# A change to a kernel

A Trainium2 kernel in raw Bass. Each change is traced through the code before it is run; then its result is given, and at the end why.

## The inputs

The reference program's inputs, by name, type and shape:

~~~text
L0_attn_x: float32 [16, 1024, 256]
L0_attn_Wq: float32 [128, 128]
L0_attn_Wk: float32 [128, 128]
L0_attn_Wv: float32 [128, 128]
L0_attn_Wo: float32 [256, 128]
L0_attn_bo: float32 [256]
L0_ffn_cn_w1: float32 [256, 256]
L0_ffn_cn_b1: float32 [256]
L0_ffn_cn_w2: float32 [256, 128]
L0_ffn_cn_b2: float32 [128]
L0_ffn_cn_w3: float32 [128, 64]
L0_ffn_cn_b3: float32 [64]
L0_ffn_cn_w4: float32 [64, 1]
L0_ffn_cn_b4: float32 [1]
L0_ffn_gc_w1: float32 [256, 128]
L0_ffn_gc_b1: float32 [128]
L0_ffn_gc_w2: float32 [128, 64]
L0_ffn_gc_b2: float32 [64]
L0_ffn_gc_w3: float32 [64, 1]
L0_ffn_gc_b3: float32 [1]
L0_ffn_adaptive_range: float32 [1]
~~~

## The kernel

This version passes the check below. Parts that the changes do not touch are left out, as marked.

~~~python
import itertools
from contextlib import ExitStack
import concourse.bass as bass
from concourse import mybir
F32 = mybir.dt.float32
BF16 = mybir.dt.bfloat16
ACT = mybir.ActivationFunctionType
ALU = mybir.AluOpType
AX = mybir.AxisListType
P = 128
BANK = 512
EPS = 1e-5
# ... lines 13 to 16 left out
NT = 8
NH = 2
TPH = 4
# ... lines 20 to 24 left out
ROWS = DH * len(TERMS)
MROWS = 3
SUM_PARTS = 2
SUM_ROWS = H * SUM_PARTS
LAID = 16 * (2 * H + NH)
LAY_AFTER = 6
LAYERS = ((1, 0, 0), (1, 0, 1), (2, 0, 0), (1, 1, 0), (3, 0, 0), (1, 1, 1), (4, 0, 0), (2, 1, 0), (3, 1, 0), (4, 1, 0))
CYCLE = len(LAYERS)
BEATS = 3 * CYCLE
# ... lines 34 to 43 left out
RING = 3
SPARE = 2
# ... lines 46 to 55 stand in the diff
GLOBAL = (0, 3, 5)
TWIST0, UPDATE0, TWIST1, UPDATE1 = 6, 7, 9, 10
SHIFT = 30
# ... lines 59 to 65 stand in the diff
    HP = H // 2
    SCALE = 1.0 / float(E // H) ** 0.5
    MU = 2 * 2 * TPH
    assert (S, E, D // H) == (1024, 256, DH)
    x_dram = a["x"].rearrange("n (p t) e -> n p t e", p=P)
    out_dram = a["out"].rearrange("n (p t) e -> n p t e", p=P)
    with ExitStack() as ctx:
        def sb(name, shape, dt=F32):
            return ctx.enter_context(nc.sbuf_tensor(name, shape, dt))
        def sem(name):
            return ctx.enter_context(nc.semaphore(name))
# ... lines 77 to 79 left out
        x_in = sb("x_in", [P, NT, E])
        x_sb = sb("x_sb", [P, NT, E])
# ... lines 82 to 85 left out
        couple = sb("couple", [P, 4, BANK])
# ... lines 87 to 92 left out
        y_sb = sb("y_sb", [P, NT, E])
        proj_sb = [sb(f"proj{h}", [P, BANK])[:, :] for h in range(2)]
        rest_sb = [sb(f"rest{h}", [P, BANK])[:, :] for h in range(2)]
        state = sb("state", [P, 2, 2, S])
# ... lines 97 to 105 left out
        b4, gb3, ar = sb("b4", [P, 1]), sb("gb3", [P, 1]), sb("ar", [P, 1])
        b4_half, gb3_half = sb("b4_half", [P, 1]), sb("gb3_half", [P, 1])
        ones = sb("ones", [P, P])
        ident = sb("ident", [P, P])
        sign = sb("sign", [P, 1])
        tenth = sb("tenth", [P, 1])
        ar_token = sb("ar_token", [P, 1])
        ar_global = sb("ar_global", [P, 1])
        shift = [sb(f"shift{k}", [P, 1]) for k in range(2)]
        warm = sb("warm", [P, 1])
        max_parts = sb("max_parts", [P, 2, 2, MU])
        max_all = sb("max_all", [P, MU])
        max_rest = sb("max_rest", [P, MU])
# ... lines 119 to 128 stand in the diff
        hg1, hg2, tg = sb("hg1", [P, 1]), sb("hg2", [D // 2, 1]), sb("tg", [P, 1])
# ... lines 130 to 135 stand in the diff
        heads_laid, sums_laid = sem("heads_laid"), [sem(f"sums_laid{h}") for h in range(NH)]
        scores_done, pv_done = sem("scores_done"), sem("pv_done")
        max_done = [sem(f"max_done{i}") for i in range(2)]
# ... lines 139 to 166 stand in the diff
            "p (j n) -> p j n", j=4)]
        ones_rows = lambda side: k_rows[64 * side + 32:64 * side + 64, :, :, :].rearrange(
            "p s h n -> p (s h n)").bitcast(F32)
        def valid(b):
            return 0 <= b < N
# ... lines 172 to 197 left out
        def bank_of(evacuated, count):
            return banks[place[evacuated.name, count]]
        def track(b):
            return (1, 0) if b == N - 1 else (0, b)
# ... lines 202 to 207 left out
        def layer_end(b, cycle, l):
# ... lines 209 to 214 stand in the diff
            def max_units(done, upto):
# ... lines 216 to 299 left out
            load(gb3[:, :], a["gb3"].partition_broadcast(P))
# ... lines 301 to 309 stand in the diff
            def ending():
                b = N - 1
                lay_heads(b, GROUPS - 1)
                e.wait_ge(norm_act[2], 4 * b)
# ... lines 314 to 331 stand in the diff
                    if valid(b) and n and n % NT == 0:
                        lay_heads(b, n // NT - 1)
                if b == N - 1:
                    ending()
                    break
                for j in range(BEATS):
# ... lines 338 to 344 left out
                    if valid(b) and j == 0:
                        if b:
                            e.wait_ge(norm_act[2], 4 * b)
                            e.wait_ge(mid_stored, 16 * b)
                        e.dma_start(x_sb[:, :, :], x_dram[b]).then_inc(x_loaded, 16)
# ... lines 350 to 355 stand in the diff
        def tensor_program(e):
# ... lines 357 to 371 left out
            def misc_bank(evacuated, count):
                return ring_bank(evacuated, count, REST)
# ... lines 374 to 440 left out
            def turn_state(b, i):
                h, f = i // 2, i % 2
                if f == 0:
                    e.wait_ge(norm_act[2], 4 * b + 2 * h + 2)
                ps = misc_bank(state_ready, 4 * b + i + 1)
                for t in range(h * TPH, (h + 1) * TPH):
# ... lines 447 to 464 stand in the diff
                    ps = misc_bank(g_act, 3 * b + 1)
                    for k in range(2):
                        m = e.matmul(ps[:, 0:1], g1[:, k, :], mean_g[:, k:k + 1], start=(k == 0), stop=(k == 1))
                    m.then_inc(g_done, 1)
                if beat == GLOBAL[1]:
                    e.wait_ge(g_act, 3 * b + 1)
                    ps = misc_bank(g_act, 3 * b + 2)
                    e.matmul(ps[0:D // 2, 0:1], g2[:, :], hg1[:, :], start=True, stop=True).then_inc(g_done, 1)
# ... lines 473 to 510 left out
            def ending():
# ... lines 512 to 514 left out
                for j in range(END_BEATS + 1):
                    for two, at in ((b - 1, j), (b, j - SHIFT)):
                        if 0 <= at < BEATS:
                            cycle, beat = divmod(at, CYCLE)
                            coupling(two, cycle, beat)
# ... lines 520 to 535 stand in the diff
            for h in range(NH):
# ... lines 537 to 545 left out
            for b in range(-1, N):
# ... lines 547 to 570 left out
                for j in range(BEATS):
# ... lines 572 to 578 left out
                    if valid(b + 2):
                        if j in TURN_X:
                            turn_x(b + 2, TURN_X.index(j))
                        if j in PROJECT_QK:
                            i = PROJECT_QK.index(j)
# ... lines 584 to 591 stand in the diff
                                project_out(b, i)
                        if j in STATE:
                            turn_state(b, STATE.index(j))
# ... lines 595 to 597 left out
        def scalar_program(e):
# ... lines 599 to 613 left out
            def normalize(i, dst, src, first, last):
                for t in range(first, last):
                    m = e.activation(dst(t), src(t), ACT.Identity, bias=offset[i][:, t:t + 1],
                                     scale=rstd[i][:, t:t + 1])
                m.then_inc(norm_act[i], 1)
# ... lines 619 to 643 left out
            def take_v(b, h):
# ... lines 645 to 647 left out
                e.activation(v_sb[:, b % 2, h * TPH:(h + 1) * TPH, :, 0:DH],
                             bank_of(v_ready, 2 * b + h + 1).rearrange("p (t h d) -> p t h d", t=TPH, h=H),
                             ACT.Copy).then_inc(v_ready, 1)
            def take_state(b, i):
                h, f = i // 2, i % 2
# ... lines 653 to 669 stand in the diff
                    e.activation(hg1[:, :], bank_of(g_act, 3 * b + 1)[:, 0:1], ACT.Gelu, bias=gb1[:, 0:1]).then_inc(g_act, 1)
                if beat == GLOBAL[1]:
                    e.wait_ge(g_done, 3 * b + 2)
                    e.activation(hg2[:, :], bank_of(g_act, 3 * b + 2)[0:D // 2, 0:1], ACT.Gelu, bias=gb2[:, 0:1]).then_inc(g_act, 1)
                if beat == GLOBAL[2]:
                    e.wait_ge(g_done, 3 * b + 3)
                    if b:
                        e.wait_ge(shift_ready, b)
# ... lines 678 to 687 left out
            def layer_out(b, cycle, l):
# ... lines 689 to 692 left out
                if layer == 1:
                    e.activation(hidden[k][:, 0, 2 * c + m, :], ps, ACT.Gelu, bias=b1[:, m:m + 1]).then_inc(hid_done[k], 1)
                if layer == 2:
                    e.activation(hidden[k][:, 1, c, :], ps, ACT.Gelu, bias=b2[:, 0:1]).then_inc(hid_done[k], 1)
                if layer == 3:
                    e.activation(hidden[k][:, 1, 2 + c, 0:HALF], ps[:, 0:HALF], ACT.Gelu,
                                 bias=b3[:, 0:1]).then_inc(hid_done[k], 1)
                if layer == 4:
                    if cycle:
# ... lines 702 to 709 stand in the diff
                        e.activation(couples[k][:, c, HALF:BANK], layer_bank(b, l, 1)[:, 0:HALF], ACT.Tanh,
                                     bias=b4_half[:, 0:1], scale=0.5).then_inc(hid_done[k], 1)
# ... lines 712 to 718 stand in the diff
                normalize(0, lambda t: x_in[:, t, 0:D], lambda t: x_in[:, t, 0:D], 2 * i, 2 * i + 2)
# ... lines 720 to 731 left out
            def ending():
                b = N - 1
                for j in range(END_BEATS + 1):
                    for two, at in ((b - 1, j), (b, j - SHIFT)):
                        if 0 <= at < BEATS:
                            cycle, beat = divmod(at, CYCLE)
                            layer_out(two, cycle, beat)
# ... lines 739 to 761 stand in the diff
                for n in range(STEPS):
# ... lines 763 to 772 left out
                for j in range(BEATS):
# ... lines 774 to 780 left out
                    if valid(b + 2):
                        for i in range(4):
                            if j == NORM0[i]:
                                if i == 0:
                                    e.wait_ge(rstd_done[0], b + 3)
# ... lines 786 to 791 left out
                        if j in SPLIT:
                            i = SPLIT.index(j)
# ... lines 794 to 807 stand in the diff
                                if i == 0:
                                    e.wait_ge(rstd_done[1], b + 1)
                                normalize(1, lambda t: y_sb[:, t, :], lambda t: y_sb[:, t, :], 2 * i, 2 * i + 2)
                            if j == NORM2[i]:
                                if i == 0:
                                    e.wait_ge(rstd_done[2], b + 1)
# ... lines 814 to 816 left out
        def vector_program(e):
# ... lines 818 to 836 left out
            def row_stats(i, src, first, last):
                for t in range(first, last):
                    m = e.bn_stats(stats[i][:, t, :], src(t))
                if last == NT:
                    m.then_inc(stats_done[i], 1)
            def row_moments(i, b):
                e.wait_ge(stats_done[i], b + 1)
                if b:
                    e.wait_ge(norm_act[i], 4 * b)
                for t in range(NT):
                    m = e.bn_aggr(moments[i][:, t, :], stats[i][:, t, :])
                m.then_inc(moments_done[i], 1)
# ... lines 849 to 862 left out
            def divide(b, h):
                half = feat_h[:, h * BANK:(h + 1) * BANK]
                e.wait_ge(sums_laid[h], 16 * SUM_PARTS * (b + 1))
                e.tensor_tensor(half, half, sums_h[:, h * BANK:(h + 1) * BANK], ALU.mult).then_inc(divided, 1)
            def twist(b, cycle, c):
                k, before = track(b)
                at = 4 * before + 2 * cycle + c
# ... lines 870 to 877 stand in the diff
                k, before = track(b)
                at = 4 * before + 2 * cycle + c
                half = state[:, b % 2, 1, c * BANK:(c + 1) * BANK]
                e.wait_ge(twist_a_done[k], at + 1)
                e.wait_ge(twist_b_done[k], at + 1)
                e.tensor_tensor(half, half, couples[k][:, 3, :], ALU.subtract).then_inc(state_b_done[k], 1)
            def mean(b):
                e.wait_ge(state_ready, 4 * (b + 1))
                e.tensor_tensor(mean_g[:, :], sums[:, :, 0], sums[:, :, 1], ALU.add).then_inc(mean_done, 1)
                e.wait_ge(mean_done, 2 * b + 1)
                e.tensor_scalar(mean_g[:, :], mean_g[:, :], 1.0 / S, None, ALU.mult).then_inc(mean_done, 1)
            def cycles(b, j, last):
                for at in range(last):
                    if j == CYCLE * at + TWIST0:
                        twist(b, at, 0)
                    if j == CYCLE * at + UPDATE0:
                        update(b, at, 0)
                    if j == CYCLE * at + TWIST1:
# ... lines 896 to 906 stand in the diff
                e.tensor_tensor(y_sb[:, rows, :], bank_of(y_taken, 4 * b + i + 1).rearrange("p (u e) -> p u e", u=2),
                                bo[:, :].unsqueeze(1).to_broadcast([P, 2, E]), ALU.add).then_inc(y_taken, 1)
            def stats_y(b, i):
                e.wait_ge(y_taken, 4 * b + i + 1)
                row_stats(1, lambda t: y_sb[:, t, :], 2 * i, 2 * i + 2)
                if i == 3:
# ... lines 913 to 920 stand in the diff
                    m = e.tensor_scalar(dst(t), src(t), rstd[i][:, t:t + 1], offset[i][:, t:t + 1], ALU.mult, ALU.add)
                return m
# ... lines 923 to 941 left out
            def ending():
                b = N - 1
                for j in range(END_BEATS + 1):
# ... lines 945 to 950 left out
                    for h in range(NH):
# ... lines 952 to 985 stand in the diff
            e.memset(max_wide[:, MROWS * MU:P], 0.0)
# ... lines 987 to 998 left out
            for b in range(-1, N):
                if b == -1:
# ... lines 1001 to 1003 left out
                    e.tensor_scalar(g3_all[:, :], ones[0:D // 2, :], g3[:, 0:1], None, ALU.mult)
                    e.tensor_scalar(b4_half[:, :], b4[:, :], 0.5, None, ALU.mult)
# ... lines 1006 to 1011 stand in the diff
                    upto = units_in_step(b, n, 2)
# ... lines 1013 to 1017 left out
                for j in range(BEATS):
                    if valid(b - 1) and j == 0:
                        mean(b - 1)
                    if valid(b + 2) and j in STATS0:
                        i = STATS0.index(j)
                        if i == 0:
                            e.wait_ge(x_in_loaded, 16 * (b + 2))
# ... lines 1025 to 1032 stand in the diff
                        for h in range(NH):
                            if j == DIVIDE[h]:
# ... lines 1035 to 1048 left out
        def gpsimd_program(e):
            taken = [0]
            def finished(instruction):
                taken[0] += 1
                instruction.then_inc(pool_step, 1)
                e.wait_ge(pool_step, taken[0])
# ... lines 1055 to 1068 left out
            def row_rstd(i, b):
                e.wait_ge(moments_done[i], b + 1)
                finished(e.tensor_scalar(rstd[i][:, :], moments[i][:, :, 1], EPS, None, ALU.add))
                finished(e.tensor_tensor(rstd[i][:, :], rstd[i][:, :], minus_half[:, :], ALU.pow))
                finished(e.tensor_scalar(offset[i][:, :], moments[i][:, :, 0], -1.0, None, ALU.mult))
                e.tensor_tensor(offset[i][:, :], offset[i][:, :], rstd[i][:, :], ALU.mult).then_inc(rstd_done[i], 1)
# ... lines 1075 to 1100 left out
            def twist(b, cycle, c):
                k, before = track(b)
                at = 4 * before + 2 * cycle + c
# ... lines 1104 to 1111 stand in the diff
                k, before = track(b)
                at = 4 * before + 2 * cycle + c
                half = state[:, b % 2, 0, c * BANK:(c + 1) * BANK]
                e.wait_ge(twist_a_done[k], at + 1)
                e.wait_ge(twist_b_done[k], at + 1)
                e.tensor_tensor(half, half, couples[k][:, 2, :], ALU.add).then_inc(state_a_done[k], 1)
            def cycles(b, j, last):
                for at in range(last):
                    if j == CYCLE * at + TWIST0:
                        twist(b, at, 0)
                    if j == CYCLE * at + UPDATE0:
                        update(b, at, 0)
                    if j == CYCLE * at + TWIST1:
                        twist(b, at, 1)
                    if j == CYCLE * at + UPDATE1:
                        update(b, at, 1)
            def make_shift(b):
                k, before = track(b)
# ... lines 1130 to 1156 stand in the diff
                    if j == GLOBAL[2]:
# ... lines 1158 to 1189 stand in the diff
                            pattern=[[-1, P]], channel_multiplier=1).then_inc(const_pool, 1)
# ... lines 1191 to 1199 left out
            for b in range(-1, N):
                for n in range(STEPS):
# ... lines 1202 to 1209 stand in the diff
                for j in range(BEATS):
# ... lines 1211 to 1218 stand in the diff
                            row_rstd(0, b + 2)
# ... lines 1220 to 1222 left out
                        if j in PROJECT_QK:
                            i = PROJECT_QK.index(j)
                            split_rest(b + 2, i // 2, i % 2)
# ... lines 1226 to 1236 stand in the diff
                        if j in ADD1:
                            add_rows(b, ADD1.index(j))
# ... lines 1239 to 1286 left out
~~~

## The check

Each version is built for the chip and then run in the instruction-level simulator with its race detector on. The run must end, and the outputs must be finite and agree with the reference within bounds. A version can fail by a data race, a semaphore race, a deadlock, NaN or inf, wrong values, a read of memory that it has not written, or a refusal by the build. The simulator fills memory that was never written with NaN and refuses most reads of bytes that still belong to an earlier tile. The race detector takes semaphore waits and drains, with what follows from them, as order. Queue order serves between TensorE's matmuls and transposes, except in the row-tile case below; on another engine it does not order a compute instruction's write after an earlier compute instruction's read, whatever the distance. It also counts as data races, when nothing orders them, two engines on one PSUM bank and 32-partition quadrant, reads included; two matmuls from different row tiles of one tiling mode into one bank and quadrant; and two Pool instructions in which different Q7 cores both read or both write the same 16 partitions, the cores being counted from each operand's start partition. A wait on an engine's compute instruction covers its earlier compute instructions. Most reads of SBUF or PSUM bytes last written under another tensor's name are refused, padding included.

## Change 1, to the kernel above

~~~diff
--- before.py
+++ after.py
@@ -46,10 +46,12 @@
 REST = 2
 LEAD = 112
 LEAD0 = 60
-LAST_BEAT, LAST_STEP = 27, 1
+RELOAD = 12
+LAY_COUPLING = (8, 11)
+FACTORS, WHOLE, CROSS, KEEP = 2, tuple(range(5, 13)), (13, 14, 15, 16), 18
+STORE, LOAD = 32, 40
 STATS0, ROOT0, NORM0, TURN_X = (0, 1, 2, 3), 3, (5, 6, 7, 8), (8, 9)
 PROJECT_QK, SPLIT, PROJECT_V = (17, 18, 23, 24), (20, 21, 26, 27), (22, 29)
-BACK, STATS3, ROOT3, NORM3, ADD_OUT = (8, 9, 10, 11), (10, 11, 12, 13), 14, (16, 17, 20, 24), 26
 INVERT, DIVIDE, WO, STATS1, ROOT1 = 2, (4, 5), (5, 5, 6, 6), (6, 6, 7, 7), 7
 NORM1, ADD1, STATS2, ROOT2 = (10, 11, 12, 13), (11, 12, 13, 15), (14, 16, 17, 18), 19
 NORM2, STATE = (21, 22, 23, 24), (26, 27, 28, 29)
@@ -59,7 +61,7 @@
 END_BEATS = SHIFT + BEATS
 END_DIVIDE, END_WO, END_Y, END_ROOT1 = (5, 6), (5, 5, 7, 7), (5, 5, 7, 7), 8
 END_NORM1, END_ROOT2, END_NORM2, END_STATE = (14, 14, 15, 16), 18, (20, 20, 21, 21), (24, 25, 26, 27)
-END_BACK, END_STATS3, END_ROOT3, END_NORM3, END_OUT = (32, 32, 34, 34), (33, 34, 34, 35), 38, (40, 41, 42, 43), 42
+END_KEEP, END_FACTORS, END_WHOLE, END_CROSS = 24, 32, 33, 35
 def attention_ffn_program(nc, a):
     N, S, E = a["x"].shape
     D = E // 2
@@ -119,10 +121,17 @@
         max_wide = sb("max_wide", [P, P], BF16)
         max_split = max_wide[:, 0:MROWS * MU].rearrange("p (s j q) -> p s j q", s=2 * 2, j=MROWS)
         max_rows = sb("max_rows", [P, 1, P], BF16)
-        stats = [sb(f"stats{i}", [P, NT, 6]) for i in range(4)]
-        moments = [sb(f"moments{i}", [P, NT, 2]) for i in range(4)]
-        rstd = [sb(f"rstd{i}", [P, NT]) for i in range(4)]
-        offset = [sb(f"offset{i}", [P, NT]) for i in range(4)]
+        stats = [sb(f"stats{i}", [P, NT, (6, 6, 12)[i]]) for i in range(3)]
+        moments = [sb(f"moments{i}", [P, NT, 2]) for i in range(3)]
+        rstd = [sb(f"rstd{i}", [P, NT]) for i in range(3)]
+        offset = [sb(f"offset{i}", [P, NT]) for i in range(3)]
+        kappa = sb("kappa", [P, 2, 3, NT])
+        kept = sb("kept", [P, 2, 4, NT])
+        parts_of_mean = sb("parts_of_mean", [P, 2, NT])
+        factor = sb("factor", [P, 6, NT])
+        scales = sb("scales", [P, 4, NT])
+        ar_third, ar_rest = sb("ar_third", [P, 1]), sb("ar_rest", [P, 1])
+        shift_token = [sb(f"shift_token{k}", [P, 1]) for k in range(2)]
         minus_half = sb("minus_half", [P, NT])
         sums = sb("sums", [P, 2, NH])
         mean_g = sb("mean_g", [P, 2])
@@ -130,6 +139,7 @@
         first_weights, weights_loaded, x_in_loaded = sem("first_weights"), sem("weights_loaded"), sem("x_in_loaded")
         first_loaded = [sem(f"first_loaded{i}") for i in range(4)]
         x_loaded, mid_stored, out_stored = sem("x_loaded"), sem("mid_stored"), sem("out_stored")
+        x_back, kappa_laid = sem("x_back"), [sem(f"kappa_laid{c}") for c in range(2)]
         rows_laid = [[sem(f"rows_laid{i}{g}") for g in range(NG)] for i in range(2)]
         pool_laid = [sem(f"pool_laid{g}") for g in range(NG)]
         max_turned, max_rows_laid = sem("max_turned"), sem("max_rows_laid")
@@ -139,28 +149,28 @@
         ffn_done = [sem(f"ffn_done{k}") for k in range(2)]
         xT_done, qk_done, v_done = sem("xT_done"), sem("qk_done"), sem("v_done")
         wo_done = sem("wo_done")
-        yT_done, fin_done, g_done = sem("yT_done"), sem("fin_done"), sem("g_done")
+        yT_done, g_done = sem("yT_done"), sem("g_done")
         exp_done, heads_evac = sem("exp_done"), sem("heads_evac")
         featx_ready, qk_evac, v_ready = sem("featx_ready"), sem("qk_evac"), sem("v_ready")
-        state_ready, fin_evac = sem("state_ready"), sem("fin_evac")
+        state_ready = sem("state_ready")
         y_taken, mid_done = sem("y_taken"), sem("mid_done")
         g_act = sem("g_act")
         hid_done, coupled = [[sem(f"{name}{k}") for k in range(2)] for name in ("hid_done", "coupled")]
-        norm_act = [sem(f"norm_act{i}") for i in range(4)]
+        norm_act = [sem(f"norm_act{i}") for i in range(3)]
         ones_laid = sem("ones_laid")
         const_dve, max_taken, max_joined = sem("const_dve"), sem("max_taken"), sem("max_joined")
         inverted, divided = sem("inverted"), sem("divided")
         mean_done = sem("mean_done")
         twist_b_done, state_b_done = [[sem(f"{name}{k}") for k in range(2)] for name in ("twist_b_done", "state_b_done")]
-        stats_done = [sem(f"stats_done{i}") for i in range(4)]
-        moments_done = [sem(f"moments_done{i}") for i in range(4)]
+        stats_done = [sem(f"stats_done{i}") for i in range(3)]
+        moments_done = [sem(f"moments_done{i}") for i in range(3)]
         const_pool, pool_step, max_cut = sem("const_pool"), sem("pool_step"), sem("max_cut")
         rest_done, low_done, added1 = sem("rest_done"), sem("low_done"), sem("added1")
-        shift_ready, last_added = sem("shift_ready"), sem("last_added")
+        shift_ready, scales_ready, out_made, moments_kept = (
+            sem("shift_ready"), sem("scales_ready"), sem("out_made"), sem("moments_kept"))
         twist_a_done, state_a_done = [[sem(f"{name}{k}") for k in range(2)] for name in ("twist_a_done", "state_a_done")]
-        end_stats, end_moments, end_rstd = sem("end_stats"), sem("end_moments"), sem("end_rstd")
-        end_norm, end_added, end_stored = sem("end_norm"), sem("end_added"), sem("end_stored")
-        rstd_done = [sem(f"rstd_done{i}") for i in range(4)]
+        end_whole, end_cross, end_added, end_stored = sem("end_whole"), sem("end_cross"), sem("end_added"), sem("end_stored")
+        rstd_done = [sem(f"rstd_done{i}") for i in range(3)]
         hidden = [p_sb, q_rows[:, N % 2, :, :].rearrange("p s n -> p (s n)").bitcast(F32).rearrange(
             "p (i j n) -> p i j n", i=2, j=4)]
         couples = [couple, k_rows[:, N % 2, 0:4, :].rearrange("p s n -> p (s n)").bitcast(F32).rearrange(
@@ -209,6 +219,14 @@
             return BEATS * b + CYCLE * cycle + l + 1
         def end_of(b, cycle, layer, c, m=0):
             return layer_end(b, cycle, LAYERS.index((layer, c, m)))
+        def by_token(tile):
+            return tile.rearrange("p (q t) -> p t q", t=TPH)
+        def other_of(b):
+            return state[:, b % 2, :, :].rearrange("p f (t e) -> p (f t) e", t=TPH)
+        QUARTER = E // 4
+        CROSSING = ((0, 2, ALU.add), (1, 3, ALU.subtract), (2, 0, ALU.subtract), (3, 1, ALU.add))
+        def quarter(tile, first, last, q):
+            return tile[:, first:last, q * QUARTER:(q + 1) * QUARTER]
         def sync_program(e):
             def load(dst, src):
                 e.dma_start(dst, src).then_inc(weights_loaded, 16)
@@ -301,9 +319,28 @@
             load(ar[:, :], a["ar"].partition_broadcast(P))
             def load_x(b):
                 e.wait_ge(xT_done, 2 * b)
-                if valid(b - 5):
-                    e.wait_ge(out_stored, 16 * (b - 4))
+                if valid(b - 4):
+                    e.wait_ge(out_stored, 16 * (b - 3))
                 e.dma_start(x_in[:, :, :], x_dram[b]).then_inc(x_in_loaded, 16)
+            def load_back(b):
+                e.wait_ge(xT_done, 2 * min(b + 4, N))
+                e.wait_ge(mid_stored, 16 * (b + 1))
+                if b:
+                    e.wait_ge(out_stored, 16 * b)
+                e.dma_start(x_in[:, :, :], out_dram[b]).then_inc(x_back, 16)
+            def lay_coupling(b, cycle, c):
+                k, before = track(b)
+                if cycle < 2:
+                    e.wait_ge(coupled[k], 4 * before + 2 * cycle + c + 1)
+                else:
+                    e.wait_ge(hid_done[k], end_of(before, cycle, 4, c))
+                if b >= 2 and cycle == 0:
+                    e.wait_ge(scales_ready, b - 1)
+                e.dma_start(kappa[:, b % 2, cycle, TPH * c:TPH * (c + 1)],
+                            couples[k][0:1, c, :]).then_inc(kappa_laid[c], 16)
+            def store_out(b):
+                e.wait_ge(out_made, b + 1)
+                e.dma_start(out_dram[b], x_in[:, :, :]).then_inc(out_stored, 16)
             load_x(1)
             for g in range(NG):
                 lay_first_rows(g)
@@ -314,18 +351,33 @@
                 e.wait_ge(mid_stored, 16 * b)
                 e.dma_start(x_sb[:, :, :], x_dram[b]).then_inc(x_loaded, 16)
                 lay_sums(b)
+                load_back(b - 1)
+                for cycle in range(3):
+                    for c in range(2):
+                        lay_coupling(b - 1, cycle, c)
+                for cycle in range(3):
+                    for c in range(2):
+                        lay_coupling(b, cycle, c)
+                    if cycle == 0:
+                        store_out(b - 1)
                 for i in range(4):
                     rows = slice(2 * i, 2 * i + 2)
-                    e.wait_ge(end_added, i + 1)
-                    e.dma_start(out_dram[b][:, rows, :], y_sb[:, rows, :]).then_inc(end_stored, 16)
+                    e.wait_ge(end_added, 4 * (i // 2) + 4)
+                    e.dma_start(out_dram[b][:, rows, :], x_sb[:, rows, :]).then_inc(end_stored, 16)
             done = 0
             for b in range(-1, N):
-                if valid(b + 2) and b + 2 >= 2:
+                if valid(b + 2) and 2 <= b + 2 < 4:
                     load_x(b + 2)
+                if valid(b - 2):
+                    lay_coupling(b - 2, 2, 1)
                 for n in range(STEPS):
                     upto = units_in_step(b, n, 2)
                     max_units(done, upto)
                     done = max(done, upto)
+                    if valid(b - 2) and n == STORE:
+                        store_out(b - 2)
+                    if valid(b - 2) and valid(b + 2) and n == LOAD:
+                        load_x(b + 2)
                     if 0 <= b < N - 1:
                         for at in range(3 * n // 2, 3 * (n + 1) // 2):
                             lay_row(b + 1, at)
@@ -350,6 +402,13 @@
                     if valid(b) and j == ADD1[3] + 1:
                         e.wait_ge(added1, 4 * (b + 1))
                         e.dma_start(out_dram[b], x_sb[:, :, :]).then_inc(mid_stored, 16)
+                    if valid(b - 1):
+                        if j == RELOAD:
+                            load_back(b - 1)
+                        for cycle in range(3):
+                            for c in range(2):
+                                if j == CYCLE * cycle + LAY_COUPLING[c]:
+                                    lay_coupling(b - 1, cycle, c)
             e.wait_ge(mid_stored, 16 * (N - 1))
             e.wait_ge(out_stored, 16 * (N - 1))
             e.wait_ge(end_stored, 16 * 4)
@@ -447,18 +506,6 @@
                     m = e.transpose(ps[:, t % TPH * P:(t % TPH + 1) * P], y_sb[:, t, f * P:(f + 1) * P],
                                     ident[:, :])
                 m.then_inc(yT_done, 1)
-            def turn_back(b, j):
-                if j % 2 == 0 and b < N - 1:
-                    e.wait_ge(last_added, 2 * b + j // 2 + 1)
-                if j % 2 == 0 and b == N - 1:
-                    e.wait_ge(state_a_done[1], 5 + j // 2)
-                    e.wait_ge(state_b_done[1], 5 + j // 2)
-                ps = misc_bank(fin_evac, 4 * b + j + 1)
-                for u in range(2):
-                    for f in range(2):
-                        m = e.transpose(ps[:, u * E + f * P:u * E + (f + 1) * P],
-                                        state[:, b % 2, f, (2 * j + u) * P:(2 * j + u + 1) * P], ident[:, :])
-                m.then_inc(fin_done, 1)
             def global_net(b, beat):
                 if beat == GLOBAL[0]:
                     e.wait_ge(mean_done, 2 * (b + 1))
@@ -520,16 +567,10 @@
                             if cycle == 0:
                                 global_net(two, beat)
                     for i in range(4):
-                        if j == BACK[i]:
-                            turn_back(b - 2, i)
                         if j == END_WO[i]:
                             project_out(b, i)
                         if j == END_STATE[i]:
                             turn_state(b, i)
-                        if j == END_BACK[i]:
-                            turn_back(b - 1, i)
-                for i in range(4):
-                    turn_back(b, i)
             e.wait_ge(const_pool, 2)
             e.wait_ge(const_dve, 1)
             spare_banks(-2)
@@ -584,8 +625,6 @@
                             project_qk(b + 2, i // 2, i % 2)
                         if j in PROJECT_V:
                             project_v(b + 2, PROJECT_V.index(j))
-                    if valid(b - 2) and j in BACK:
-                        turn_back(b - 2, BACK.index(j))
                     if valid(b):
                         for i in range(4):
                             if j == WO[i]:
@@ -653,17 +692,12 @@
                 e.wait_ge(yT_done, 4 * b + i + 1)
                 if i == 0:
                     if b >= 2:
-                        e.wait_ge(fin_done, 4 * (b - 1))
+                        e.wait_ge(out_made, b - 1)
                     if b:
                         e.wait_ge(mean_done, 2 * b)
-                e.activation(state[:, b % 2, f, h * BANK:(h + 1) * BANK], bank_of(state_ready, 4 * b + i + 1), ACT.Copy,
+                e.activation(by_token(state[:, b % 2, f, h * BANK:(h + 1) * BANK]),
+                             bank_of(state_ready, 4 * b + i + 1).rearrange("p (t q) -> p t q", t=TPH), ACT.Copy,
                              accum_out=sums[:, f, h:h + 1]).then_inc(state_ready, 1)
-            def take_back(b, j):
-                e.wait_ge(fin_done, 4 * b + j + 1)
-                if j == 0 and 0 < b < N - 1:
-                    e.wait_ge(out_stored, 16 * b)
-                e.activation((y_sb if b == N - 1 else x_in)[:, 2 * j:2 * j + 2, :],
-                             bank_of(fin_evac, 4 * b + j + 1).rearrange("p (u e) -> p u e", u=2), ACT.Copy).then_inc(fin_evac, 1)
             def global_net(b, beat):
                 if beat == GLOBAL[0]:
                     e.wait_ge(g_done, 3 * b + 1)
@@ -702,8 +736,8 @@
                         before = 4 * batches + 2 * cycle - 1 + c
                         e.wait_ge(twist_a_done[k], before)
                         e.wait_ge(twist_b_done[k], before)
-                    elif 0 < b < N - 1:
-                        e.wait_ge(last_added, 2 * b - 1 + c)
+                    if b or cycle:
+                        e.wait_ge(kappa_laid[c], 16 * (3 * b + cycle))
                     if b == N - 1:
                         e.activation(couples[k][:, c, 0:HALF], layer_bank(b, l, 0)[:, 0:HALF], ACT.Tanh,
                                      bias=b4_half[:, 0:1], scale=0.5)
@@ -712,7 +746,7 @@
                     else:
                         e.activation(couples[k][:, c, :].rearrange("p (s n) -> p s n", s=2), coupling_banks(l), ACT.Tanh,
                                      bias=b4_half[:, 0:1], scale=0.5).then_inc(hid_done[k], 1)
-                    if cycle < 2 or b == N - 1:
+                    if cycle < 2:
                         scale_coupling(b, cycle, l)
             e.wait_ge(rstd_done[0], 1)
             for i in range(4):
@@ -739,23 +773,14 @@
                             if cycle == 0:
                                 global_net(two, beat)
                     for i in range(4):
-                        if j == BACK[i]:
-                            take_back(b - 2, i)
-                        if j == NORM3[i]:
-                            if i == 0:
-                                e.wait_ge(rstd_done[3], b - 1)
-                            normalize(3, lambda t: x_in[:, t, :], lambda t: x_in[:, t, :], 2 * i, 2 * i + 2)
                         if j == END_STATE[i]:
                             take_state(b, i)
-                        if j == END_BACK[i]:
-                            take_back(b - 1, i)
-                        if j == END_NORM3[i]:
-                            if i == 0:
-                                e.wait_ge(rstd_done[3], b)
-                            normalize(3, lambda t: x_in[:, t, :], lambda t: x_in[:, t, :], 2 * i, 2 * i + 2)
                 for h in range(NH):
-                    for i in range(2 * h, 2 * h + 2):
-                        take_back(b, i)
+                    e.wait_ge(scales_ready, N + h)
+                    for t in range(h * TPH, (h + 1) * TPH):
+                        m = e.activation(y_sb[:, t, :], x_sb[:, t, :], ACT.Identity, bias=scales[:, 3, t:t + 1],
+                                         scale=scales[:, 1, t:t + 1])
+                    m.then_inc(end_cross, 1)
             for b in range(-1, N):
                 if b == 0:
                     e.wait_ge(const_dve, 2)
@@ -794,14 +819,6 @@
                             split_mid(b + 2, i // 2, i % 2)
                         if j in PROJECT_V:
                             take_v(b + 2, PROJECT_V.index(j))
-                    if valid(b - 2):
-                        if j in BACK:
-                            take_back(b - 2, BACK.index(j))
-                        for i in range(4):
-                            if j == NORM3[i]:
-                                if i == 0:
-                                    e.wait_ge(rstd_done[3], b - 1)
-                                normalize(3, lambda t: x_in[:, t, :], lambda t: x_in[:, t, :], 2 * i, 2 * i + 2)
                     if valid(b):
                         for i in range(4):
                             if j == NORM1[i]:
@@ -870,8 +887,6 @@
                 e.wait_ge(coupled[k], at + 1)
                 if at:
                     e.wait_ge(state_b_done[k], at)
-                if 0 < b < N - 1 and (cycle, c) == (0, 0):
-                    e.wait_ge(last_added, 2 * b)
                 e.tensor_tensor(couples[k][:, 3, :], couples[k][:, c, :], state[:, b % 2, 0, c * BANK:(c + 1) * BANK],
                                 ALU.mult).then_inc(twist_b_done[k], 1)
             def update(b, cycle, c):
@@ -896,11 +911,6 @@
                         twist(b, at, 1)
                     if j == CYCLE * at + UPDATE1:
                         update(b, at, 1)
-            def stats_out(b, i):
-                e.wait_ge(fin_evac, 4 * b + i + 1)
-                row_stats(3, lambda t: x_in[:, t, :], 2 * i, 2 * i + 2)
-                if i == 3:
-                    row_moments(3, b)
             def take_y(b, i):
                 rows = slice(2 * i, 2 * i + 2)
                 e.wait_ge(wo_done, 4 * b + i + 1)
@@ -913,8 +923,13 @@
                     row_moments(1, b)
             def stats_x(b, i):
                 e.wait_ge(added1, 4 * b + i + 1)
-                row_stats(2, lambda t: x_sb[:, t, :], 2 * i, 2 * i + 2)
+                if b and i == 0:
+                    e.wait_ge(moments_kept, b)
+                for t in range(2 * i, 2 * i + 2):
+                    e.bn_stats(stats[2][:, t, 0:6], x_sb[:, t, :].rearrange("p (q e) -> p q e", q=4)[:, 0:4:3, :])
+                    m = e.bn_stats(stats[2][:, t, 6:12], x_sb[:, t, QUARTER:3 * QUARTER])
                 if i == 3:
+                    m.then_inc(stats_done[2], 1)
                     row_moments(2, b)
             def shift_and_scale(i, dst, src, first, last):
                 for t in range(first, last):
@@ -952,34 +967,21 @@
                         if j == END_DIVIDE[h]:
                             divide(b, h)
                     cycles(b - 1, j, 2)
-                    cycles(b, j - SHIFT, 3)
+                    cycles(b, j - SHIFT, 2)
                     for i in range(4):
-                        if j == STATS3[i]:
-                            stats_out(b - 2, i)
                         if j == END_Y[i]:
                             end_y(b, i)
                         if j == END_NORM1[i]:
                             end_norm1(b, i)
                         if j == END_NORM2[i]:
                             end_norm2(b, i)
-                        if j == END_STATS3[i]:
-                            stats_out(b - 1, i)
                 for h in range(NH):
-                    for i in range(2 * h, 2 * h + 2):
-                        e.wait_ge(fin_evac, 4 * b + i + 1)
-                        for t in range(2 * i, 2 * i + 2):
-                            m = e.bn_stats(stats[0][:, t, :], y_sb[:, t, :])
-                    m.then_inc(end_stats, 1)
-                    e.wait_ge(end_stats, h + 1)
-                    for t in range(h * TPH, (h + 1) * TPH):
-                        m = e.bn_aggr(moments[0][:, t, :], stats[0][:, t, :])
-                    m.then_inc(end_moments, 1)
-                for i in range(4):
-                    rows = slice(2 * i, 2 * i + 2)
-                    e.wait_ge(end_rstd, i // 2 + 1)
-                    shift_and_scale(0, lambda t: y_sb[:, t, :], lambda t: y_sb[:, t, :], 2 * i, 2 * i + 2).then_inc(end_norm, 1)
-                    e.wait_ge(end_norm, i + 1)
-                    e.tensor_tensor(y_sb[:, rows, :], y_sb[:, rows, :], x_sb[:, rows, :], ALU.add).then_inc(end_added, 1)
+                    first, last = h * TPH, (h + 1) * TPH
+                    e.wait_ge(scales_ready, N + h)
+                    for t in range(first, last):
+                        m = e.tensor_scalar(x_sb[:, t, :], x_sb[:, t, :], scales[:, 0, t:t + 1], scales[:, 2, t:t + 1],
+                                            ALU.mult, ALU.add)
+                    m.then_inc(end_whole, 1)
             e.memset(sign[0:D // 2, :], 1.0)
             e.memset(sign[D // 2:D, :], -1.0)
             e.memset(heads_ps[:, :], 0.0)
@@ -1006,6 +1008,8 @@
                     e.tensor_scalar(gb3_half[:, :], gb3[:, :], 0.5, None, ALU.mult)
                     e.tensor_scalar(tenth[:, :], sign[:, :], 0.1, None, ALU.mult)
                     e.tensor_scalar(ar_token[:, :], sign[:, :], ar[:, 0:1], 0.3, ALU.mult, ALU.mult)
+                    e.tensor_scalar(ar_third[:, :], ar[:, :], 0.3, None, ALU.mult)
+                    e.tensor_scalar(ar_rest[:, :], ar[:, :], 0.7, None, ALU.mult)
                     e.tensor_scalar(ar_global[:, :], sign[:, :], ar[:, 0:1], 0.7, ALU.mult,
                                     ALU.mult).then_inc(const_dve, 1)
                 for n in range(STEPS):
@@ -1025,8 +1029,6 @@
                         row_stats(0, lambda t: x_in[:, t, :], 2 * i, 2 * i + 2)
                         if i == 3:
                             row_moments(0, b + 2)
-                    if valid(b - 2) and j in STATS3:
-                        stats_out(b - 2, STATS3.index(j))
                     if valid(b):
                         if j == INVERT:
                             invert(b)
@@ -1104,8 +1106,6 @@
                 e.wait_ge(coupled[k], at + 1)
                 if at:
                     e.wait_ge(state_a_done[k], at)
-                if 0 < b < N - 1 and (cycle, c) == (0, 0):
-                    e.wait_ge(last_added, 2 * b)
                 e.tensor_tensor(couples[k][:, 2, :], couples[k][:, c, :], state[:, b % 2, 1, c * BANK:(c + 1) * BANK],
                                 ALU.mult).then_inc(twist_a_done[k], 1)
             def update(b, cycle, c):
@@ -1130,27 +1130,72 @@
                 e.wait_ge(g_act, 3 * (b + 1))
                 if 0 < b < N - 1:
                     e.wait_ge(coupled[0], 4 * b)
-                e.tensor_scalar(shift[k][:, :], tg[:, :], ar_global[:, 0:1], tenth[:, 0:1], ALU.mult,
-                                ALU.add).then_inc(shift_ready, 1)
-            def store_out(b):
-                e.wait_ge(norm_act[3], 4 * (b + 1))
-                e.wait_ge(mid_stored, 16 * (b + 1))
-                e.dma_start(out_dram[b], x_in[:, :, :], accum_op=ALU.add).then_inc(out_stored, 16)
-            def last_half(b, c):
-                cols = slice(c * BANK, (c + 1) * BANK)
-                real, other = state[:, b % 2, 0, cols], state[:, b % 2, 1, cols]
-                e.wait_ge(hid_done[0], end_of(b, 2, 4, c))
-                finished(e.tensor_scalar(couple[:, c, :], couple[:, c, :], ar_token[:, 0:1], shift[0][:, 0:1], ALU.mult,
+                e.tensor_scalar(shift_token[k][:, :], tg[:, :], ar_rest[:, 0:1], 0.1, ALU.mult, ALU.add)
+                finished(e.tensor_scalar(shift[k][:, :], tg[:, :], ar_global[:, 0:1], tenth[:, 0:1], ALU.mult,
                                          ALU.add))
-                if c == 0:
-                    e.wait_ge(state_a_done[0], 4 * b + 4)
-                    e.wait_ge(state_b_done[0], 4 * b + 4)
-                else:
-                    e.wait_ge(last_added, 2 * b + 1)
-                e.tensor_tensor(couple[:, 2, :], couple[:, c, :], other, ALU.mult)
-                finished(e.tensor_tensor(couple[:, 3, :], couple[:, c, :], real, ALU.mult))
-                e.tensor_tensor(real, real, couple[:, 2, :], ALU.add)
-                e.tensor_tensor(other, other, couple[:, 3, :], ALU.subtract).then_inc(last_added, 1)
+                e.sem_inc(shift_ready, 1)
+            def keep(b):
+                r, off, cross, spread = (kept[:, b % 2, i, :] for i in range(4))
+                d, d2 = parts_of_mean[:, 0, :], parts_of_mean[:, 1, :]
+                e.wait_ge(rstd_done[2], b + 1)
+                e.tensor_tensor(d, stats[2][:, :, 7], stats[2][:, :, 1], ALU.subtract)
+                e.tensor_tensor(d2, stats[2][:, :, 10], stats[2][:, :, 4], ALU.subtract)
+                e.tensor_tensor(spread, rstd[2][:, :], rstd[2][:, :], ALU.mult)
+                e.tensor_copy(off, offset[2][:, :])
+                finished(e.tensor_copy(r, rstd[2][:, :]))
+                e.tensor_tensor(spread, spread, moments[2][:, :, 1], ALU.mult)
+                finished(e.tensor_tensor(d, d, d2, ALU.add))
+                finished(e.tensor_scalar(d, d, 0.25, None, ALU.mult))
+                finished(e.tensor_tensor(cross, d, r, ALU.mult))
+                e.sem_inc(moments_kept, 1)
+            def factors(b, first, last):
+                cols = slice(first, last)
+                k1, k2, k3 = (kappa[:, b % 2, i, cols] for i in range(3))
+                r, off, cross, spread = (kept[:, b % 2, i, cols] for i in range(4))
+                f = [factor[:, i, cols] for i in range(6)]
+                whole, turned, whole_off, turned_off = (scales[:, i, cols] for i in range(4))
+                for c in range(first // TPH, last // TPH):
+                    e.wait_ge(kappa_laid[c], 16 * 3 * (b + 1))
+                e.tensor_tensor(f[0], k1, k2, ALU.mult)
+                finished(e.tensor_tensor(f[1], k1, k2, ALU.add))
+                e.tensor_scalar(k3, k3, ar_third[:, 0:1], shift_token[track(b)[0]][:, 0:1], ALU.mult, ALU.add)
+                finished(e.tensor_scalar(f[0], f[0], -1.0, 1.0, ALU.mult, ALU.add))
+                e.tensor_tensor(f[2], f[1], k3, ALU.mult)
+                finished(e.tensor_tensor(f[3], f[0], k3, ALU.mult))
+                e.tensor_tensor(f[0], f[0], f[2], ALU.subtract)
+                finished(e.tensor_tensor(f[1], f[1], f[3], ALU.add))
+                e.tensor_tensor(f[2], f[0], f[0], ALU.mult)
+                e.tensor_tensor(f[3], f[1], f[1], ALU.mult)
+                finished(e.tensor_tensor(f[4], f[1], cross, ALU.mult))
+                e.tensor_tensor(f[5], f[4], f[4], ALU.mult)
+                finished(e.tensor_tensor(f[2], f[2], f[3], ALU.add))
+                finished(e.tensor_tensor(f[2], f[2], spread, ALU.mult))
+                finished(e.tensor_tensor(f[2], f[2], f[5], ALU.subtract))
+                finished(e.tensor_scalar(f[2], f[2], 0.0, EPS, ALU.max, ALU.add))
+                finished(e.tensor_tensor(f[2], f[2], minus_half[:, cols], ALU.pow))
+                e.tensor_tensor(f[0], f[0], f[2], ALU.mult)
+                e.tensor_tensor(f[1], f[1], f[2], ALU.mult)
+                finished(e.tensor_tensor(f[4], f[4], f[2], ALU.mult))
+                e.tensor_tensor(whole, f[0], r, ALU.mult)
+                e.tensor_tensor(turned, f[1], r, ALU.mult)
+                e.tensor_tensor(turned_off, f[1], off, ALU.mult)
+                finished(e.tensor_tensor(f[3], f[0], off, ALU.mult))
+                e.tensor_scalar(whole, whole, 1.0, None, ALU.add)
+                finished(e.tensor_tensor(whole_off, f[3], f[4], ALU.subtract))
+                e.sem_inc(scales_ready, 1)
+            def whole_rows(b, t):
+                if t == 0:
+                    e.wait_ge(x_back, 16 * (b + 1))
+                finished(e.tensor_scalar(other_of(b)[:, t, :], x_in[:, t, :], scales[:, 1, t:t + 1], scales[:, 3, t:t + 1],
+                                         ALU.mult, ALU.add))
+                finished(e.tensor_scalar(x_in[:, t, :], x_in[:, t, :], scales[:, 0, t:t + 1], scales[:, 2, t:t + 1],
+                                         ALU.mult, ALU.add))
+            def cross_rows(b, i):
+                to, come, op = CROSSING[i]
+                m = e.tensor_tensor(quarter(x_in, 0, NT, to), quarter(x_in, 0, NT, to), quarter(other_of(b), 0, NT, come), op)
+                finished(m)
+                if i == 3:
+                    e.sem_inc(out_made, 1)
             def ending():
                 b = N - 1
                 for j in range(END_BEATS + 1):
@@ -1158,32 +1203,30 @@
                         make_shift(b - 1)
                     if j == GLOBAL[2] + SHIFT:
                         make_shift(b)
-                    if j == LAST_BEAT:
-                        last_half(b - 1, 0)
-                    if j == BEATS:
-                        last_half(b - 1, 1)
                     cycles(b - 1, j, 2)
-                    cycles(b, j - SHIFT, 3)
-                    if j == ROOT3:
-                        row_rstd(3, b - 2)
-                    if j == ADD_OUT:
-                        store_out(b - 2)
+                    cycles(b, j - SHIFT, 2)
                     if j == END_ROOT1:
                         row_rstd(1, b)
                     if j == END_ROOT2:
                         row_rstd(2, b)
-                    if j == END_ROOT3:
-                        row_rstd(3, b - 1)
-                    if j == END_OUT:
-                        store_out(b - 1)
+                    if j == END_KEEP:
+                        keep(b)
+                    if j == END_FACTORS:
+                        factors(b - 1, 0, NT)
+                    if j == END_WHOLE:
+                        for t in range(NT):
+                            whole_rows(b - 1, t)
+                    if j == END_CROSS:
+                        for i in range(4):
+                            cross_rows(b - 1, i)
                 for h in range(NH):
-                    half = slice(h * TPH, (h + 1) * TPH)
-                    e.wait_ge(end_moments, h + 1)
-                    finished(e.tensor_scalar(rstd[0][:, half], moments[0][:, half, 1], EPS, None, ALU.add))
-                    finished(e.tensor_tensor(rstd[0][:, half], rstd[0][:, half], minus_half[:, half], ALU.pow))
-                    finished(e.tensor_scalar(offset[0][:, half], moments[0][:, half, 0], -1.0, None, ALU.mult))
-                    e.tensor_tensor(offset[0][:, half], offset[0][:, half], rstd[0][:, half],
-                                    ALU.mult).then_inc(end_rstd, 1)
+                    first, last = h * TPH, (h + 1) * TPH
+                    factors(b, first, last)
+                    e.wait_ge(end_whole, h + 1)
+                    e.wait_ge(end_cross, h + 1)
+                    for to, come, op in CROSSING:
+                        e.tensor_tensor(quarter(x_sb, first, last, to), quarter(x_sb, first, last, to),
+                                        quarter(y_sb, first, last, come), op).then_inc(end_added, 1)
             e.memset(ident[:, :], 0.0).then_inc(const_pool, 1)
             e.wait_ge(const_pool, 1)
             e.affine_select(out=ident[:, :], in_=ident[:, :], compare_op=ALU.not_equal, fill=1.0, base=0,
@@ -1202,8 +1245,15 @@
                     upto = units_in_step(b, n, 2)
                     max_units(done, upto)
                     done = max(done, upto)
-                    if valid(b - 2) and n == LAST_STEP:
-                        last_half(b - 2, 1)
+                    if valid(b - 2):
+                        if n == FACTORS:
+                            factors(b - 2, 0, NT)
+                        if n in WHOLE:
+                            whole_rows(b - 2, WHOLE.index(n))
+                        if n in CROSS:
+                            cross_rows(b - 2, CROSS.index(n))
+                    if valid(b - 1) and n == KEEP:
+                        keep(b - 1)
                 if b == N - 1:
                     ending()
                     break
@@ -1211,8 +1261,6 @@
                     if valid(b - 1):
                         if j == GLOBAL[2]:
                             make_shift(b - 1)
-                        if j == LAST_BEAT:
-                            last_half(b - 1, 0)
                         cycles(b - 1, j, 2)
                     if valid(b + 2):
                         if j == ROOT0:
@@ -1226,11 +1274,6 @@
                         if j in SPLIT:
                             i = SPLIT.index(j)
                             split_low(b + 2, i // 2, i % 2)
-                    if valid(b - 2):
-                        if j == ROOT3:
-                            row_rstd(3, b - 2)
-                        if j == ADD_OUT:
-                            store_out(b - 2)
                     if valid(b):
                         if j == ROOT1:
                             row_rstd(1, b)
~~~

### Trace

1. Hunks in order.
 - Constants: the `BACK`/`STATS3`/`NORM3` beats go; `RELOAD`, `LAY_COUPLING`, `FACTORS`, `WHOLE`, `CROSS`, `KEEP`, `STORE`, `LOAD` and the `END_*` beats arrive.
 - Buffers: `stats[2]` becomes [P,8,12], set 3 goes; `kappa`, `kept`, `parts_of_mean`, `factor`, `scales`, `ar_third`, `ar_rest`, `shift_token` are new.
 - Semaphores: `x_back`, `kappa_laid`, `scales_ready`, `out_made`, `moments_kept`, `end_whole`, `end_cross` arrive; `last_added`, `fin_*`, `end_stats` and others go.
 - Sync: `load_x` wait moved, plus `load_back`, `lay_coupling`, `store_out`.
 - Tensor: `turn_back` removed.
 - Scalar: `take_state` writes permuted, `kappa_laid` wait, `scale_coupling` only for `cycle < 2`, final `end_cross` pass.
 - Vector: `stats_x` takes quarters, two new constants, final `end_whole` pass.
 - Pool: `keep`, `factors`, `whole_rows`, `cross_rows` replace `last_half` and `store_out`.

2. Algebra. The rotation is a per-token complex multiplier: cycle c gives a' = a + k·b, b' = b − k·a. With z = a − ib this is z' = (1+ik)z, since (1+ik)(a−ib) = a+kb + i(ka−b). The product (1+ik1)(1+ik2)(1+ik3) has f0 = 1−k1k2 and f1 = k1+k2, then real f0−f1k3 and imaginary f1+f0k3. The code has `f[2]=f1*k3`, `f[3]=f0*k3`, `f0-=f2`, `f1+=f3`. This matches. Does `twist` read old values of both halves? `couples[k][:,2]` uses half 1 and `[:,3]` half 0 before either update, so it does.

3. Which row feeds kappa? `couples[k][0:1, c, :]` is partition 0. The removed `last_half` scaled by `ar_token = sign*ar*0.3`, `ar_global = sign*ar*0.7` and `tenth = sign*0.1`. `sign` is +1 on partitions 0 to 63, and `CROSSING` adds for 0←2 and 3←1 and subtracts for 1←3 and 2←0. So for partitions 64 to 127 of half 0 the sign flips, as CROSSING has it. For `f=1` (quarters 2, 3): 2 −= k·q0, 3 += k·q1. This matches. Cycle 3 uses `ar_third*tanh + shift_token`, where `shift_token = tg*0.7ar + 0.1`, the unsigned form. `tg` is a [P,1] column; whether its partitions all agree is in left-out lines. The old path used it per partition over features of one token, and `mean`/`g3_all` (g3 broadcast over 128 columns) makes all partitions equal.

4. Are the couplings equal across features? `b4` is a broadcast column and `layer_bank` is per token; partition 0 alone represents a token only if layer 4's weights are replicated. `g3_all` shows that pattern for the global net; the layer-4 weights are left out, but the [P,1] `b4` suggests the same.

5. Order of tokens. `by_token(tile)` turns (q t) into p t q, so column q·4+t receives token-tile t, partition q. Row t has token rows p. So within a half the column is 4q + t. `kappa[:, b%2, cycle, 4c:4c+4]` from `couples[0:1, c, :]` of 512 elements: the DMA pairs source [1,512] with destination [128,4], element 4q+t to (q,t). This is the wanted layout. The shapes differ, [1,512] against [128,4]; element counts agree. Is a shape mismatch refused? The deciding builder rule is unprinted; an existing left-out load of the `lay_*` kind cannot be compared. No printed line refuses it.

6. Does the permuted `state` change the coupling and state consumers? Layer inputs read state by columns; the result is per column, so it stays consistent. The mean uses `accum_out`, which ignores order. The input of `accum_out` is [P,4,128] on both sides. It closes.

7. Waits on `kappa_laid[c]`: scalar waits `16*(3*b+cycle)` before writing couples column c for (b, cycle). Increments on channel c before that are 3b + cycle. The track for the last batch is buffer 1, yet the count is global across batches. In the ending, sync lays (b−1, 0..2) then (b, 0..2). Scalar in the interleave: batch b begins 30 − SHIFT later, at j=30, after batch b−1's 30 beats, so cycle 0 of batch N−1 needs 3(N−1) lays: all of N−2's. These need `hid_done[0]` of N−2 only. No cycle appears there. Sync order: `lay_sums(b)` and `load_back(b-1)` come first; `load_back` needs `mid_stored` 16·(N−1) (batches 0..N−2), `xT_done` 2N, and `out_stored` 16·(N−2), that is store N−3. Before the ending, at the last trip, `store_out(N-3)` was issued at `n == STORE`. Its `out_made` comes from `CROSS` steps at b=N−1. It closes.

8. Steady state of `x_in`. At trip b: sync's `load_x(b+2)` at n=40 waits `xT_done` 2(b+2) and, for b+2 ≥ 4, `out_stored` 16(b−1). Store of b−2 is the (b−1)th, so it matches. Then at `RELOAD` j=12 `load_back(b-1)` waits `xT_done 2*min(b+4,N)`. For batch b−1 that is 2(b+3): batches through b+2 turned. `turn_x(b+2)` at beats 8, 9 does that. For b−1=N−2, min gives N. Does `xT_done` cover the other reader of `x_in`, the vector's `row_stats` and scalar's normalize? They precede the transpose through waits. It closes. For b=0 no reload; at b=1 `load_back(0)` waits `xT_done` min(8,2N)=8, batches 0..3. Batch 3 loads at b=1 for b+2=3 under `2 <= b+2 < 4`. It closes.

9. `lay_coupling(b-1, 2, 1)` at `CYCLE*2 + 11 = 31`, beyond BEATS=30, hence the explicit `lay_coupling(b-2, 2, 1)` at the head of the next trip; in order. `lay_coupling` for b≥2, cycle 0, waits `scales_ready` b−1: factors of b−2, protecting `kappa[b%2]`. Here c=1 also waits. The write of kappa c=0 for batch b−1 happens at trip b, beat 8; factors of b−3 ran at trip b−1. It closes.

10. Now `coupled[k]` for cycles 0 and 1: does the DMA read after `scale_coupling`? It waits `coupled`, yes. Overwrite of column c in a later cycle waits `kappa_laid`. For cycle 2 the raw tanh is read after `hid_done`. The next batch's cycle 0 waits kappa 3b. The twist readers of columns 0, 1 from cycle 1 must be ordered too: cycle 2 waits `before = 4*batches + 2*cycle - 1 + c`, and cycle 2 now has no scaling and no twist, so batches counts 4. For b≥1, cycle 0's writer needs only kappa, whose third lay follows cycle 2's write, itself behind the twists. The `couples[2..3]` temporaries are guarded by `state_*_done`. It closes.

11. The tanh form: `ACT.Tanh, scale=0.5, bias=b4_half` gives a half-argument tanh. Cycles 0/1 scale it in `scale_coupling`, which is left out; cycle 2 of the last batch formerly also used `scale_coupling`, with `shift[1]`, while others used `last_half` with the same `ar_token`, `shift`. So factors' `ar_third*k3+shift_token` is equal for both.

12. `state` reuse as `other_of(b)`. `whole_rows` writes state[b%2] of batch b−2 at trip b, n in 5..12; `take_state` of batch b at beat 26 waits `out_made` b−1. Readers of state[b−2]: the layer matmuls, twists and updates of trip b−1. Cycle 2's layers read state; their end precedes `hid_done` → `kappa_laid` → `factors` wait 48(b+1). That covers layer 1 reads through the chain. Updates by vector of cycle 1 feed those layers. It closes.

13. `shift_token[k]` is written by `make_shift` at b's cycle 0 and read by `factors` later on Pool. The next `make_shift(b+1)` at beat 5 follows `factors(b)` on the same engine; every reader in `factors` is `finished`. The first `tensor_scalar` in `make_shift` is followed by a `finished` instruction; per the Trainium skill's GPSIMD page a wait covers one instruction's cores, and the check counts earlier ones too. Is `shift_token[1]` written? `track(N-1)` gives 1, at `GLOBAL[2] + SHIFT`. It closes.

14. `keep`: `bn_stats` of the strided outer quarters gives one 6-wide record over [P,2,64] input; columns 1, 4 are the even/odd means. The outer view `[:, 0:4:3, :]` has 2×64 elements; whether `bn_stats` accepts a 3-D input with a 6-wide output is a builder matter. `bn_aggr` takes 12 columns as two records. Quarters 1,2 minus 0,3: cross mean needed is mean(turned), where turned = [q2, −q3, −q0, q1]; its mean is (q2+q1−q0−q3)/4 in quarter means. Each record's mean over 128 elements is the half sum of the even and odd means, so d+d2 = 2(Mi−Mo) with Mi=(q1+q2)/2; thus d+d2 = q1+q2−q0−q3, times 0.25. It matches. The mean of the rotated normalized row is then f1·cross, its variance (f0²+f1²)·spread plus cross terms: the second moment is (f0²+f1²)·E[z²], with E[z²]=spread as z has zero mean. It subtracts f4². It matches.

15. Output: out = mid + f0·f2·(r·mid+off) ± f1·f2·(r·other+off) − f4·f2. The `turned_off` term is added inside the crossed quantity and signed with it; `whole` gains 1. It matches. Is `x_sb` in the end still the mid rows? `norm2` writes elsewhere by `dst`; in the unchanged code the end adds `x_sb`, so it holds mid.

16. Pool core rule: `x_in`, `state`, `scales` all start at partition 0, so cores coincide. `cross_rows` i=2 reads and writes quarter 2 of `x_in` from `other_of` quarter 0: `finished` each. In the ending, the four `CROSSING` adds touch disjoint quarters; each increments `end_added`, and sync waits 4 or 8. Vector and scalar both read `x_sb`, but vector writes `x_sb` in place. In `ending`, vector after `scales_ready >= N+h` does `e.tensor_scalar(x_sb[:, t, :], x_sb[:, t, :], ...)`, and scalar, after the same wait, does `e.activation(y_sb[:, t, :], x_sb[:, t, :], ...)`. Is either ordered behind the other? Vector's waits are only `scales_ready`; scalar's `end_cross` increments are awaited only by Pool. Vector waits on no `end_cross`. So for h=0, t=0, scalar's read of `x_sb[:,0,:]` and vector's write of the same bytes are unordered. The crossed part could also take scaled rows.

17. Weighing: step 16 is certain for the detector on every schedule, as both engines release on one count, and no line between joins them. Steps 5 and 14 leave builder questions open but show no refusal. The forecast is a data race on `x_sb` in the final batch.

Verdict before the run: it fails with a data race (chance of passing: 5 in 100).

### Result

The version failed with a data race.

~~~text
RaceCondition: Single-core race (core 0)
READ(x_sb) without proper synchronization with prior op WRITE(x_sb) which is DVE instruction #5436, but this READ is only synchronized with DVE instructions through #5435.
Prior Instruction I-46075 : DVE TensorScalarPtr wait:S[scales_ready]>=16 out=[dt.float32@x_sb_set:[[2048, 128], [1, 256]]] in=[dt.float32@x_sb_set:[[2048, 128], [1, 256]], dt.float32@scales_set:[[32, 128], [1, 1]], dt.float32@scales_set+16:[[32, 128], [1, 1]]] op0=AluOpType.mult reverse0=False op1=AluOpType.add reverse1=False apply_transpose=False is_tensor_scalar_addr=False is_scalar_tensor_tensor=False is_tensor_tensor_scan=False negate_second_output=False 
Current Instruction I-35479 : ACT Activation wait:S[scales_ready]>=16 out=[dt.float32@y_sb_set:[[2048, 128], [1, 256]]] in=[dt.float32@x_sb_set:[[2048, 128], [1, 256]], dt.float32@scales_set+24:[[32, 128], [1, 1]], dt.float32@scales_set+8:[[32, 128], [1, 1]], 0] func=ActivationFunctionType.Identity 
~~~

## Trying a fix

Step 16 found this: the DVE write #5436 of `x_sb` and the ACT read of it both wait only for `scales_ready` >= 16. The vector pass must also wait for `end_cross`, because ACT needs the unscaled rows. No other printed pair shows this slip.

~~~diff
--- before.py
+++ after.py
@@ -979,4 +979,5 @@
                     first, last = h * TPH, (h + 1) * TPH
                     e.wait_ge(scales_ready, N + h)
+                    e.wait_ge(end_cross, h + 1)
                     for t in range(first, last):
                         m = e.tensor_scalar(x_sb[:, t, :], x_sb[:, t, :], scales[:, 0, t:t + 1], scales[:, 2, t:t + 1],
~~~

`end_cross` reaches h + 1 after the scalar engine's four reads of that half, so the in-place write follows them and `y_sb` takes unscaled rows. No cycle arises: scalar waits only for `scales_ready`, and Pool raises the second count after `end_whole` 1. The later `end_cross` increment follows the counted one. The remaining risk is a hidden second fault, chiefly wrong values from the new closed form. Chance of passing: 85 in 100.

The patched version passed the check.

The run confirms that one added wait removes the race and that the outputs stay within bounds; the patched version was not run on a chip. The patch cures the fault. It gives up the overlap of Vector's and Scalar's passes over the same half; a destination for Vector other than `x_sb`, with Pool's adds and the store moved to it, would keep it. Vector's `scales_ready` wait is now implied by `end_cross`, so it is redundant but harmless.

## Why change 1 failed

The check takes waits and drains, with what follows from them, as order. Release by one count gives two engines none between them. The Trainium skill's page "Trainium Architecture — The Big Picture" calls unsynchronized concurrent access to one memory a real hazard. A chip could be harmed too: Scalar could take rows that Vector had already scaled. Before the change the closing pass only read `x_sb`, while Vector's in-place work fell on `y_sb` behind `fin_evac`.

The trace in hindsight. The forecast was right. Step 16 decided it, down to h=0, t=0.

Step 7's "batch b begins 30 − SHIFT later" is false: `SHIFT = 30` makes that 0, while `(b, j - SHIFT)` starts the last batch 30 beats later, at j=30. Step 7's "These need `hid_done[0]` of N−2 only" is false too: in `lay_coupling` only cycle 2 waits for `hid_done`; cycles 0 and 1 wait for `coupled[k]`, and cycle 0 also for `scales_ready` where b is at least 2.

Step 13's "every reader in `factors` is `finished`" is false: the `k3` instruction reading `shift_token` is a bare `e.tensor_scalar`; the next instruction is the finished one, and its wait covers it.

Steps 3, 4 and 11 leaned on left-out weights and on the left-out `scale_coupling`; steps 5 and 14 on builder rules. The patched version passes with those lines unchanged, which settles steps 5 and 14 for the build and the value doubts within the bounds of this check.

To carry over. When a change makes two engines work on one buffer, check whether either writes bytes that the other touches. If one does, look for a wait, or a chain of waits through other engines, that leads from one access to the other. Release by the same semaphore value gives none, and a third engine waiting for both orders neither against the other.
